# A change to a kernel

A Trainium2 kernel in raw Bass. Each change is traced through the code before it is run; then its result is given, and at the end why.

## The inputs

The reference program's inputs, by name, type and shape:

~~~text
x: float32 [4, 256, 256]
fside_BxS2xS2_0: float32 [4, 256, 256]
ctx_1024: float32 [4, 256, 128]
L0_attn_w_kv_a: float32 [256, 320]
L0_attn_q_a_gamma: float32 [192]
L0_attn_w_qb: float32 [192, 3072]
L0_attn_kv_a_gamma: float32 [64]
L0_attn_w_kvb: float32 [64, 4096]
L0_attn_w_o: float32 [2048, 256]
L0_ffn_router_w: float32 [32, 256]
L0_ffn_e_bias: float32 [32]
L0_ffn_W_gate: float32 [32, 256, 128]
L0_ffn_W_up: float32 [32, 256, 128]
L0_ffn_W_down: float32 [32, 128, 256]
L0_ffn_shared_gate: float32 [256, 256]
L0_ffn_shared_up: float32 [256, 256]
L0_ffn_shared_down: float32 [256, 256]
~~~

## The kernel

This version passes the check below. Parts that the changes do not touch are left out, as marked.

~~~python
from contextlib import ExitStack
import concourse.bass as bass
from concourse import mybir
ALU = mybir.AluOpType
ACT = mybir.ActivationFunctionType
AX = mybir.AxisListType
F32 = mybir.dt.float32
BF16 = mybir.dt.bfloat16
U32 = mybir.dt.uint32
P = 128
B, S, D = 4, 256, 256
NT = B * S // P
NJ = S // P
KD = D // P
NH, DN, DR, DV, QL, KL = 16, 128, 64, 128, 192, 64
DQK = KL + DR
# ... lines 17 to 22 stand in the diff
SLOTS = E * CAP
NS = SLOTS // P
XG = 4
NG_E = E // XG
XR = 64
NPAIR = E // 2
# ... lines 29 to 31 left out
MIXED = (5, 6, 7)
FINISH = ("combine", 0), ("mix", 5), ("combine", 1), ("mix", 6), ("combine", 2), ("combine", 3), ("mix", 7), (
    "combine", 4)
I = 128
WE = 2 * KD * I + D
NVEC = QL + KL + E
NFOLD = QL + 2 * KL + D
SM_SCALE = 1.0 / float(DN + DR) ** 0.5
# ... lines 40 to 52 stand in the diff
CROSS_AND_ROUTE = (
    ("x_stats", 0), ("x_norm", 2), ("x_T", 4), ("x_smooth", 2), ("x_scale", 1), ("x_back", 4),
    ("x_qscale", 1), ("x_round", 2), ("x_qT", 4), ("x_mm", 3), ("x_tanh", 1), ("x_gate", 1), ("x_smooth2", 2),
# ... lines 56 to 63 stand in the diff
FILL = (
    ("x_stats", ("r_groups", 2)), ("x_norm", ("r_best", 2)), ("x_T", ("r_choose", 2)),
# ... lines 66 to 74 left out
def plan():
# ... lines 76 to 83 stand in the diff
        places[at - 4].append(("ln1_stats", b))
        places[at - 2].append(("ln1_norm", b))
        for t in (2 * b, 2 * b + 1):
# ... lines 87 to 94 stand in the diff
        places[4 * NH * b + (WX_AT if b else WX_FIRST)].append(("wx", b))
        if b == B - 1:
            break
        at = 4 * NH * (b + 1) + Y_AT
# ... lines 99 to 105 left out
        for kind, gap in CROSS_AND_ROUTE:
            at += gap if b < B - 2 else min(gap, 3)
            if b == B - 2 and kind.startswith("scatter"):
                break
# ... lines 110 to 116 stand in the diff
            elif what == "scores":
                steps.append(("scores", hn))
            elif what == "norm" and hn >= 1:
                steps.append(("norm", hn - 1))
            elif what == "probsT" and hn >= 3:
# ... lines 122 to 131 stand in the diff
    steps += [("norm", NHU - 1), ("probsT", NHU - 3), ("y_first", 2 * b), ("probsT", NHU - 2),
              ("pv", NHU // 2 - 2), ("y_first", 2 * b + 1), ("probsT", NHU - 1)]
    steps += [step for step in left[:n] if step[0] != "r_logit"] + [("pv", NHU // 2 - 1), ("tail",)]
# ... lines 135 to 139 left out
    for kind, _ in CROSS_AND_ROUTE:
# ... lines 141 to 162 left out
    steps += [("gather", t) for t in range(NT) if t not in MIXED]
    steps += FINISH
    return steps
# ... lines 166 to 172 stand in the diff
    "s_gate": [("sg", 1)], "s_up": [("su", 1)], "s_down": [("sd", 1)],
# ... lines 174 to 176 left out
class Ring:
    def __init__(self, steps):
        self.at = {}
        filled, emptied, n = [0] * NBANK, [0] * NBANK, 0
        ring = list(range(NBANK))
        self.before_attention = None
        for step in steps:
            if step[0] == "attention":
# ... lines 185 to 201 stand in the diff
    y_dram = nc.dram_tensor("expert_out", (E * XR, D), F32, kind="Internal").ap()
    with ExitStack() as stack:
        def sb(name, shape, dt=F32):
            return stack.enter_context(nc.sbuf_tensor(name, shape, dt))
        def sem(name):
            return stack.enter_context(nc.semaphore(name))
        psum = stack.enter_context(nc.psum_tensor("psum", [P, NBANK, 512], F32))
        ps_pt = psum[:, BANK_PT, :]
        ps_o = psum[:, BANK_O, :]
        cst = sb("consts", [P, NCONST])
# ... lines 212 to 217 left out
        vec = sb("vectors", [P, NVEC])
        gam_q, gam_kv, bias_e = vec[:, 0:QL], vec[:, QL:QL + KL], vec[:, QL + KL:]
# ... lines 220 to 225 left out
        reg_b = sb("region_b", [P, 8192])
        reg_c = sb("region_c", [P, 4096])
        reg_g = sb("region_g", [P, 4096])
        reg_h = sb("region_h", [P, 4096])
# ... lines 230 to 242 stand in the diff
        def ybuf(g):
            o = (NS * D + g * 2 * D) % (NG_E * 2 * D)
            return reg_h[:, o:o + 2 * D]
# ... lines 246 to 254 left out
        def gate_up_of(e):
            return home(e)[:, 0:2 * KD * I].rearrange("p (k m) -> p k m", k=KD)
        def down_of(e):
# ... lines 258 to 264 stand in the diff
        act_s = reg_t[:, 1024:2048].rearrange("p (u k t) -> p u k t", u=2, k=2)
        th = reg_t[:, 2048:3072].rearrange("p (u q) -> p u q", u=4)
        hE = reg_r[:, 0:512].rearrange("p (u q) -> p u q", u=2)
        hET = reg_r[:, 512:1024].rearrange("p (u q) -> p u q", u=2)
        hn_f = reg_r[:, 0:512].rearrange("p (j d) -> p j d", j=NJ)
# ... lines 270 to 276 stand in the diff
        meta = reg_r[:, 1024 + NLATE:1024 + NLATE + 9 * NPAIR].rearrange("p (i m) -> p i m", i=NPAIR)
        wsel = reg_r[:, 1600:1600 + 5 * NPAIR].rearrange("p (m i) -> p m i", m=5)
        onehot = reg_b[:, 2048:8192].rearrange("p (i t) -> p i t", i=NPAIR)
        zeros = reg_g[:, 3584:4096]
        ssq = sb("sum_squares", [P, NT, 2])
# ... lines 282 to 289 stand in the diff
        stats = sb("bn_stats", [P, 2, 6])
        mv = sb("mean_var", [P, 3, NT, 2])
# ... lines 292 to 303 left out
        sc = sb("scores", [P, 3, NJ * E])
# ... lines 305 to 313 left out
        scat = sb("slot_scatter", [P, NT, TOPK], U32)
# ... lines 315 to 335 stand in the diff
        block = stack.enter_context(nc.Block())
        def c_(o, n):
            return cst[:, o:o + n]
        ident = c_(C_ID, P)
        masks = c_(C_MASK, 2 * P)
        def bank(item):
            return psum[:, ring.at[item][0], :]
        def wait_empty(eng, item):
            k, before, _, _ = ring.at[item]
            if before:
                eng.wait_ge(bank_emptied[k], before)
        def wait_filled(eng, item):
            k, _, filled, _ = ring.at[item]
            eng.wait_ge(bank_filled[k], filled)
        def wait_emptied(eng, item):
            k, _, _, after = ring.at[item]
            eng.wait_ge(bank_emptied[k], after)
        def fills(ins, item):
            ins.then_inc(bank_filled[ring.at[item][0]], 1)
        def empties(ins, item):
            ins.then_inc(bank_emptied[ring.at[item][0]], 1)
        step_no = {}
        for step in steps:
            kind = "ln" if step[0] in ("ln1_stats", "x_stats", "r_stats") else step[0]
            step_no[step] = sum(1 for k in step_no.values() if k[0] == kind), kind
# ... lines 361 to 386 stand in the diff
            sp.dma_start(cxT[:], ctx_t).then_inc(ld["cx"], 16)
            sp.dma_start(rwT[:], router_t).then_inc(ld["rw"], 16)
            sp.dma_start(shT[:], shared_t).then_inc(ld["sh"], 16)
            sp.wait_ge(sg["zeros_ready"], 1)
            xz = xp_dram.rearrange("(p a) d -> p (a d)", p=P)
# ... lines 392 to 409 stand in the diff
            sp.dma_start(late, consts[:, NCONST:NCONST + NLATE]).then_inc(ld["late"], 16)
            for b in range(B):
                sp.wait_ge(scattered[b], 16 * NJ * TOPK)
# ... lines 413 to 417 left out
            for side in range(2):
                sp.dma_start(meta[side * XR:side * XR + CAP], slots[side, :, :, W_TOK:]).then_inc(ld["meta"], 16)
            yv = y_dram.rearrange("(i p) d -> p i d", p=P)
            def store_outputs(i):
                wait_emptied(sp, ("dn", i))
                sp.dma_start(yv[:, 2 * i:2 * i + 2, :], ybuf(i).rearrange("p (i d) -> p i d", i=2)
                             ).then_inc(y_stored[i], 16)
            for e in range(NHOME, E):
                if (e - NHOME) % XG == 0:
                    wait_filled(sp, ("dn", (e - NHOME) // XG))
# ... lines 428 to 433 left out
            for i, (_, t) in enumerate(FINISH):
                sp.wait_ge(sg["combined"], i + 1)
                sp.dma_start(ov[:, t, :], xres[:, t, :]).then_inc(sg["out_stored"], 16)
            sp.wait_ge(sg["out_stored"], 16 * NT)
        @block.tensor
        def _(pe):
            def mm(out_, lhsT, rhs, first=True, last=True):
                return nc.tensor.matmul(out_, lhsT, rhs, start=first, stop=last)
# ... lines 442 to 445 left out
            def turn(out_, in_, idn=None):
                return nc.tensor.transpose(out_, in_, ident if idn is None else idn)
            def bf(item):
                return bank(item).bitcast(BF16)
            for step in steps:
                kind, a = step[0], step[1:]
                if kind == "setup":
                    pe.wait_ge(ld["consts"], 16)
                elif kind == "hT":
                    t, = a
                    pe.wait_ge(sg["h_ready"], nth("ln1_stats", t // NJ) + 1)
# ... lines 457 to 460 left out
                elif kind == "fused":
                    t, = a
                    if t == 0:
                        pe.wait_ge(ld["wkva"], 16)
# ... lines 465 to 470 left out
                elif kind == "latT":
                    t, = a
# ... lines 473 to 480 stand in the diff
                    wait_empty(pe, step)
                    for i in range(2):
                        w = folded(2 * p + i)
                        wkT = w[:, QL:QL + KL]
                        mm_halves(bank(step)[:, i * KL:(i + 1) * KL], w[:, 0:P], wkT)
                        mm(bank(step)[0:64, 128 + i * KL:128 + (i + 1) * KL], w[:, P:QL], wkT)
                    for i in range(2):
# ... lines 488 to 514 stand in the diff
                    b, n = hn // NH, hn % NH
# ... lines 516 to 530 stand in the diff
                    if hn >= 1:
# ... lines 532 to 535 left out
                elif kind == "pv":
# ... lines 537 to 539 left out
                    if pr % 2 == 0 and pr:
# ... lines 541 to 550 stand in the diff
                    pe.wait_ge(sg["exp_done"], NHU)
                    pe.wait_ge(sg["probsT_copied"], NHU)
                    pe.wait_ge(sg["heads_copied"], NHU // GH)
# ... lines 554 to 566 left out
                elif kind == "x_T":
                    b, = a
                    item = ("xT", b)
                    pe.wait_ge(sg["h_ready"], nth("x_stats", b) + 1)
# ... lines 571 to 576 left out
                elif kind == "x_back":
                    b, = a
                    for item, src in ((("xs", b), xsT), (("ws", b), wsT)):
                        if item[0] == "xs":
                            wait_emptied(pe, ("xT", b))
                        else:
                            pe.wait_ge(sg["scaledT_w"], b + 1)
# ... lines 584 to 589 left out
                elif kind == "x_qT":
                    b, = a
                    item = ("xqT", b)
                    if b == 0:
                        pe.wait_ge(sg["consts_ready"], 1)
                    pe.wait_ge(sg["q_ready"], b + 1)
# ... lines 596 to 736 left out
                elif kind == "mix":
                    t, = a
                    pe.wait_ge(sg["onehot_ready"], NPAIR)
                    wait_emptied(pe, ("dn", NG_E - 1))
                    wait_empty(pe, step)
                    c0 = MIXED.index(t) * P
# ... lines 743 to 753 left out
                elif kind == "down":
# ... lines 755 to 758 left out
                    for pair in range(XG // 2):
                        for side in range(2):
                            e = g * XG + 2 * pair + side
                            c0 = pair * P + side * XR
# ... lines 763 to 766 left out
        def _(act):
            def copy(out_, in_, scale=1.0):
                return nc.scalar.activation(out_, in_, ACT.Copy, scale=scale)
            for step in steps:
                kind, a = step[0], step[1:]
                if kind == "hT":
                    t, = a
                    wait_filled(act, step)
                    if t >= 2:
                        wait_filled(act, ("fused", t - 2))
                    empties(copy(hT_f[:, t % 2, :], bank(step)[:, 0:256]), step)
                elif kind == "fused":
                    t, = a
                    wait_filled(act, step)
                    if t >= 1:
                        act.wait_ge(sg["squares_ready"], t)
                        act.wait_ge(sg["lat_ready"], t)
# ... lines 784 to 789 left out
                elif kind == "latT":
                    t, = a
# ... lines 792 to 817 stand in the diff
                    pr = probs[:, hn % 4, :]
# ... lines 819 to 822 left out
                elif kind == "probsT" and a[0] % 2 != PT_DVE:
# ... lines 824 to 827 left out
                    copy(probsT[:, hn % 4, :], ps_pt[:, 0:384]).then_inc(sg["probsT_copied"], 1)
# ... lines 829 to 839 left out
                elif kind == "x_scale":
                    b, = a
                    act.wait_ge(sg["smooth_ready"], b + 1)
# ... lines 843 to 848 left out
                elif kind == "x_qscale":
                    b, = a
                    act.wait_ge(sg["inv_ready"], b + 1)
# ... lines 852 to 868 left out
                elif kind == "x_tanh":
                    b, = a
                    wait_emptied(act, ("h1", b))
                    nc.scalar.activation(gu[:, 2, :], gu[:, 0, :], ACT.Tanh, scale=0.5).then_inc(sg["gate_tanh"], 1)
# ... lines 873 to 939 left out
        def _(dve):
# ... lines 941 to 959 left out
            for step in steps:
                kind, a = step[0], step[1:]
                if kind == "setup":
                    v.memset(zeros, 0.0).then_inc(sg["zeros_ready"], 1)
                    link(v.memset(ones_bf[:], 1.0))
                elif kind == "ln1_stats":
                    b, = a
                    dve.wait_ge(ld[f"x{b}"], 16)
                    ln_stats(0, b)
                elif kind == "ln1_norm":
# ... lines 970 to 974 left out
                    if b == 0:
                        dve.wait_ge(ld["consts"], 16)
                        v.tensor_copy(id_bf[:], ident)
                        v.tensor_copy(tri_bf[:], c_(C_TRI, P)).then_inc(sg["consts_ready"], 1)
                elif kind == "latents":
                    t, = a
                    if t == 0:
                        dve.wait_ge(ld["vec"], 16)
                    dve.wait_ge(sg["rms_ready"], t + 1)
# ... lines 984 to 992 stand in the diff
                    kp = fused_s[:, QL + KL:QL + KL + DR]
                    o = (t % NJ) * DR
                    v.tensor_tensor(kr[:, 0, :], kp, c_(C_COS + o, DR), ALU.mult)
# ... lines 996 to 1026 stand in the diff
                    link(v.reciprocal(rsum[:, hn, :], sums[:, hn, :]))
                    pr = probs[:, hn % 4, :]
# ... lines 1029 to 1031 left out
                elif kind == "scores":
                    hn, = a
                    dve.wait_ge(sg["scores_ready"], hn + 1)
# ... lines 1035 to 1042 left out
                elif kind == "probsT":
                    hn, = a
                    if hn % 2 == PT_DVE:
# ... lines 1046 to 1048 left out
                        v.tensor_copy(probsT[:, hn % 4, :], ps_pt[:, 0:384]).then_inc(sg["probsT_copied"], 1)
                elif kind == "y_add":
# ... lines 1051 to 1054 left out
                    if t == NT - 1:
                        v.memset(xpT[:, :, SLOTS:], 0.0).then_inc(sg["padding_ready"], 1)
                elif kind == "wx":
                    b, = a
                    if b == 0:
                        dve.wait_ge(ld["fs"], 16)
                        dve.wait_ge(ld["cx"], 16)
# ... lines 1062 to 1112 left out
                    v.tensor_scalar(qb[:], qa, ROUND, ROUND, ALU.add, ALU.subtract).then_inc(sg["q_ready"], 1)
# ... lines 1114 to 1287 left out
                    empties(v.scalar_tensor_tensor(es[:, 1, :], es[:, 0, :], 1.0, bank(("sg", b)),
                                                   ALU.add, ALU.mult), ("sg", b))
# ... lines 1290 to 1320 left out
                elif kind == "slot_weights":
                    dve.wait_ge(ld["late"], 16)
                    dve.wait_ge(ld["meta"], 32)
# ... lines 1324 to 1330 left out
                elif kind == "onehot":
                    i, = a
                    if i == 0:
                        wait_filled(dve, ("dn", (SLOTS_A + SLOTS_B - 1) // XG))
                    v.tensor_scalar(onehot[:, i, :], late[:, NPAIR:], meta[:, i, 0:1], wsel[:, TOPK, i:i + 1],
                                    ALU.is_equal, ALU.mult).then_inc(sg["onehot_ready"], 1)
# ... lines 1337 to 1342 left out
                elif kind == "combine":
# ... lines 1344 to 1347 left out
                    for k in range(TOPK):
                        n = (t % 2) * TOPK + k
                        dve.wait_ge(gathered[n], 16 * (t // 2 + 1))
                        ins = v.scalar_tensor_tensor(xres[:, t, :], gbuf[:, n, :], wtok[:, t, k:k + 1],
# ... lines 1352 to 1356 left out
        def _(pool):
# ... lines 1358 to 1363 left out
            for step in steps:
                kind, a = step[0], step[1:]
                if kind == "setup":
# ... lines 1367 to 1375 stand in the diff
                    tt = slice(NJ * b, NJ * (b + 1))
                    pool.wait_ge(sg["ln_stats"], nth(*step) + 1)
# ... lines 1378 to 1380 left out
                elif kind == "fused":
                    t, = a
                    pool.wait_ge(sg["squares_ready"], t + 1)
                    link(g.tensor_scalar(weps[:, t, :], ssq[:, t, :], EPS_RMS, None, ALU.add))
# ... lines 1385 to 1395 stand in the diff
                    g.tensor_tensor(sm[:, b, 4:6], sm[:, b, 2:4], pos_half[:].broadcast_to([P, 2]), ALU.pow
                                    ).then_inc(sg["smooth_root"], 1)
# ... lines 1398 to 1419 left out
                elif kind == "gather":
                    t, = a
                    if t == 0:
                        pool.wait_ge(sg["gather_ready"], B)
# ... lines 1424 to 1427 left out
                    for k in range(TOPK):
                        n = (t % 2) * TOPK + k
                        g.indirect_dma_start(
                            out=gbuf[:, n, :], out_offset=None, in_=y_dram,
                            in_offset=bass.IndirectOffsetOnAxis(ap=gath[:, t, k:k + 1], axis=0),
# ... lines 1433 to 1439 stand in the diff
    c[:, C_TRI:C_TRI + P] = i[:, None] < i[None, :]
    freq = (1.0 / np.float32(10000.0) ** (np.arange(0, DR, 2, dtype=np.float32) / np.float32(DR))).astype(np.float32)
    for j in range(NJ):
        angle = (np.arange(P, dtype=np.float32) + np.float32(j * P))[:, None] * freq[None, :]
        cos, sin = np.cos(angle).astype(np.float32), np.sin(angle).astype(np.float32)
# ... lines 1445 to 1456 stand in the diff
    f = {n: np.asarray(a) for n, a in inputs.items()}
    wqb = f["L0_attn_w_qb"].reshape(QL, NH, DN + DR)
    wkvb = f["L0_attn_w_kvb"].reshape(KL, NH, 2 * DN)
    wo = f["L0_attn_w_o"].reshape(NH, P, D)
    fold = np.concatenate([wqb[:, :, 0:DN].transpose(2, 1, 0), wkvb[:, :, 0:DN].transpose(2, 1, 0),
                           wkvb[:, :, DN:].transpose(2, 1, 0), wo.transpose(1, 0, 2)], 2)
    tiled = lambda a, k: a.reshape((k, P) + a.shape[1:]).swapaxes(0, 1)
    gate, up, down = (f["L0_ffn_W_" + n] for n in ("gate", "up", "down"))
# ... lines 1465 to 1483 stand in the diff
    import numpy as _np
# ... lines 1485 to 1490 left out
    for name, a in given.items():
        arrays[f"in_{name}_dram"] = a
        args.append(nc.dram_tensor(f"in_{name}_dram", a.shape, _mybir.dt.from_np(a.dtype), kind="ExternalInput").ap())
    args.append(nc.dram_tensor("out_0_dram", (B, S, D), F32, kind="ExternalOutput").ap())
# ... lines 1495 to 1497 left out
~~~

## The check

Each version is built for the chip and then run in the instruction-level simulator with its race detector on. The run must end, and the outputs must be finite and agree with the reference within bounds. A version can fail by a data race, a semaphore race, a deadlock, NaN or inf, wrong values, a read of memory that it has not written, or a refusal by the build. The simulator fills memory that was never written with NaN and refuses most reads of bytes that still belong to an earlier tile.

## Change 1, to the kernel above

~~~diff
--- before.py
+++ after.py
@@ -17,6 +17,7 @@
 HC = 4
 GH = 4
 NHU = B * NH
+NCH = NHU // HC
 E, TOPK, NG, TKG = 32, 4, 8, 3
 EG = E // NG
 CAP = 40
@@ -40,13 +41,15 @@
 EPS_LN, EPS_RMS, EPS_Q, QMAX = 1e-5, 1e-6, 1e-6, 127.0
 ROUND = 12582912.0
 NOSLOT = 4096.0
-BANK_S, BANK_PT, BANK_O, BANK_Q, BANK_W = 0, 2, 3, 4, 5
+BANK_S, BANK_PT, BANK_O, BANK_R, BANK_W = 0, 2, 3, 4, 5
 NBANK = 8
 PT_DVE = 0
 C_ID, C_MASK, C_TRI, C_COS, C_SIN, C_I32, C_I8, C_SLOT0 = 0, 128, 384, 512, 640, 768, 800, 808
 C_TOKEN = 840
 NCONST = C_TOKEN + NT
+NROPE = 3 * S
 C_EXPERT, C_MIXED = NCONST, NCONST + NPAIR
+C_ROPE = C_MIXED + 128 * len(MIXED)
 NLATE = NPAIR + len(MIXED) * P
 SLOTS_A, SLOTS_B, SLOTS_C = 9, 10, 5
 NHOME = SLOTS_A + SLOTS_B + SLOTS_C
@@ -56,8 +59,8 @@
     ("x_scale2", 1), ("x_back2", 4), ("x_qscale2", 1), ("x_round2", 2), ("x_qT2", 4), ("x_mm2", 3),
     ("r_stats", 1), ("r_norm", 2), ("r_T", 4), ("r_logit", 3), ("r_groups", 1), ("r_best", 0),
     ("r_choose", 1), ("r_weights", 2), ("r_pos", 4), ("r_slots", 1)) + tuple((f"scatter{i}", 4) for i in range(NJ * TOPK))
-EVEN_SLOT = ("scores", 0, "norm", 1, "q", "probsT", 2, "qT", 3)
-ODD_SLOT = ("norm", "scores", "rope", 0, "probsT", 1, "pv", 2, 3)
+EVEN_SLOT = ("scores", 0, "norm", 1, "q_rope", "probsT", "rope", "q_latent", 2, 3)
+ODD_SLOT = ("norm", "scores", 0, "probsT", 1, "pv", 2, 3)
 Y_AT, WX_AT, WX_FIRST = 19, 55, 11
 PREP_AT = (4, 0), (5, 3), (6, 10), (7, 13)
 FRONT_AT, FRONT_GAPS, FRONT_NEXT = (6, 36, 50), (0, 2, 5, 8), 4
@@ -76,8 +79,7 @@
     places = [[] for _ in range(4 * NHU + 200)]
     steps = [("setup",), ("ln1_stats", 0), ("ln1_norm", 0), ("hT", 0), ("hT", 1), ("fused", 0), ("fused", 1),
              ("latents", 0), ("latents", 1), ("prepM", 0), ("latT", 0), ("prepM", 1), ("latT", 1),
-             ("q", 0, 0), ("rope", 0, 0), ("q", 1, 0), ("rope", 1, 0), ("prepM", 2), ("prepM", 3),
-             ("qT", 0, 0), ("qT", 1, 0), ("q", 0, 1), ("rope", 0, 1)]
+             ("q_rope", 0), ("rope", 0), ("q_latent", 0), ("prepM", 2), ("prepM", 3)]
     for p, at in PREP_AT:
         places[at].append(("prepM", p))
     for b, at in zip((1, 2, 3), FRONT_AT):
@@ -87,8 +89,6 @@
             for kind, gap in zip(("hT", "fused", "latents", "latT"), FRONT_GAPS):
                 places[at + gap].append((kind, t))
             at += FRONT_NEXT
-    units = [(NJ * b + j, c) for b in range(B) for c in range(NH // HC) for j in range(NJ)]
-    ahead = 3
     def late(kind, b):
         return ("scatter", b, int(kind[7:])) if kind.startswith("scatter") else (kind, b)
     for b in range(B):
@@ -110,7 +110,7 @@
             places[at].append(late(kind, b))
     steps += [("attention",)]
     for hn in range(NHU):
-        u = hn // 2 + ahead
+        u = hn // HC + 1
         for what in ODD_SLOT if hn % 2 else EVEN_SLOT:
             if what in (0, 1, 2, 3):
                 steps += places[4 * hn + what]
@@ -122,10 +122,8 @@
                 steps.append(("probsT", hn - 3))
             elif what == "pv" and hn >= 5:
                 steps.append(("pv", (hn - 5) // 2))
-            elif what in ("q", "rope") and u < len(units):
-                steps.append((what,) + units[u])
-            elif what == "qT" and u <= len(units):
-                steps.append(("qT",) + units[u - 1])
+            elif what in ("q_rope", "rope", "q_latent") and hn % HC < 2 and u < NCH:
+                steps.append((what, u))
     b = B - 1
     left = [step for place in places[4 * NHU:] for step in place]
     n = left.index(("r_groups", b - 1)) if ("r_groups", b - 1) in left else 0
@@ -166,7 +164,7 @@
 ITEMS = {
     "hT": [("hT", 1)], "fused": [("fused", 1)], "latT": [("latT", 1)],
     "prepM": [("prepM", 1)],
-    "q": [("q", 1)], "qT": [("qT", 1)], "y_first": [("y", 1)],
+    "q_rope": [("q_rope", 1), ("q_latent", 1)], "y_first": [("y", 1)],
     "x_T": [("xT", 1)], "x_back": [("xs", 1), ("ws", 1)], "x_qT": [("xqT", 1), ("xb", 1)],
     "x_mm": [("h1", 1)], "x_back2": [("as", 1)], "x_qT2": [("aqT", 1), ("wb", 1)], "x_mm2": [("h2", 1)],
     "r_T": [("h3T", 1)], "r_logit": [("logit", 1)], "r_pos": [("pos", 1)],
@@ -185,17 +183,17 @@
                 self.before_attention = list(emptied)
                 ring = list(range(BANK_W, NBANK))
             elif step[0] == "tail":
-                ring = list(range(NBANK))
+                ring, n = list(range(NBANK)), 0
             for name, empties in ITEMS.get(step[0], []):
-                if name == "q" and self.before_attention:
-                    k = BANK_Q
+                if name == "q_rope" and self.before_attention:
+                    k = BANK_R
                 else:
                     k = ring[n % len(ring)]
                     n += 1
                 self.at[(name,) + step[1:]] = (k, emptied[k], filled[k] + 1, emptied[k] + empties)
                 filled[k] += 1
                 emptied[k] += empties
-def decoder_layer(nc, x, w_kv_a, vectors, fold, rope0, rope1, fside_t, ctx_t, router_t, shared_t, experts, consts, out):
+def decoder_layer(nc, x, w_kv_a, vectors, fold, rope0, rope1, rope_t, fside_t, ctx_t, router_t, shared_t, experts, consts, out):
     steps = plan()
     ring = Ring(steps)
     xp_dram = nc.dram_tensor("expert_rows", (SLOTS, XW), F32, kind="Internal").ap()
@@ -230,13 +228,18 @@
         def folded(h):
             c, o = h // HC, (h % HC) * NFOLD
             return reg_b[:, o:o + NFOLD] if c == NH // HC - 1 else reg_a[:, c * HC * NFOLD + o:c * HC * NFOLD + o + NFOLD]
-        qT = reg_b[:, 4096:6144].rearrange("p (c h t) -> p c h t", c=2, h=HC)
+        tables = reg_b[:, 2304:3072]
+        cos_t = tables[:, 0:S].rearrange("p (o t) -> p o t", o=1).broadcast_to([P, 2, S])
+        sin_t = tables[:, S:].rearrange("p (o t) -> p o t", o=2)
+        qT = reg_b[:, 3072:5120].rearrange("p (c h t) -> p c h t", c=2, h=HC)
+        kT2 = reg_b[:, 5120:6144].rearrange("p (b m) -> p b m", b=B)
+        rp = reg_b[:, 6144:7168].rearrange("p (u o t) -> p u o t", u=2, o=2)
+        rx = reg_b[:, 7168:8192].rearrange("p (u o t) -> p u o t", u=2, o=2)
         wf0 = reg_c[:, 0:2048].rearrange("p (c m) -> p c m", c=NH // HC)
-        wf1 = reg_c[:, 2048:4096].rearrange("p (c m) -> p c m", c=NH // HC)
+        wf1 = reg_c[:, 2048:3072].rearrange("p (c m) -> p c m", c=NH // HC)
         oT = reg_g[:, :].rearrange("p (b i t) -> p b i t", b=2, i=NH // 2)
         xpT = reg_g[:, 0:KD * (SLOTS + XR - CAP)].rearrange("p (k s) -> p k s", k=KD)
-        kv = reg_h[:, 0:1024].rearrange("p (t m) -> p t m", t=NT)
-        kT = reg_h[:, 1024:2048].rearrange("p (b m) -> p b m", b=B)
+        kT = reg_h[:, 0:1024].rearrange("p (b m) -> p b m", b=B)
         qn0 = reg_h[:, 2048:3072].rearrange("p (t m) -> p t m", t=NT)
         qn1 = reg_h[:, 3072:4096].rearrange("p (t m) -> p t m", t=NT)
         rows = reg_h[:, 0:NS * D].rearrange("p (i d) -> p i d", i=NS)
@@ -258,7 +261,6 @@
             return home(e)[:, 2 * KD * I:WE]
         reg_t = sb("region_t", [P, 3072])
         reg_r = sb("region_r", [P, 2048])
-        wkva = reg_b[:, 6144:6784].rearrange("p (k n) -> p k n", k=KD)
         probs = reg_t[:, 0:1536].rearrange("p (u q) -> p u q", u=4)
         probsT = reg_t[:, 1536:3072].rearrange("p (u q) -> p u q", u=4)
         es = reg_t[:, 0:1024].rearrange("p (u q) -> p u q", u=2)
@@ -270,7 +272,7 @@
         hT_f = reg_r[:, 512:1024].rearrange("p (i m) -> p i m", i=2)
         fused_s = reg_r[:, 1024:1344]
         sq = reg_r[:, 1408:1664]
-        qn = reg_r[:, 1664:1664 + 2 * QL].rearrange("p (i m) -> p i m", i=2)
+        qn = reg_c[:, 3072:3072 + 2 * (QL + KL)].rearrange("p (i m) -> p i m", i=2)
         qa = reg_r[:, 0:1024].rearrange("p (i d) -> p i d", i=4)
         gu = reg_r[:, 1024:2048].rearrange("p (i d) -> p i d", i=4)
         late = reg_r[:, 1024:1024 + NLATE]
@@ -282,8 +284,8 @@
         rrms = sb("rrms", [P, NT, 2])
         weps = sb("rms_eps", [P, NT, 2])
         kr = sb("k_rope_tmp", [P, 2, DR])
-        qs = sb("q_chunk", [P, 2, HC * DQK])
-        qr = sb("q_rope_tmp", [P, 2, HC * DR])
+        wkva = sb("w_kv_a", [P, KD, QL + KL + DR])
+        kv = sb("kv", [P, NT, DR + KL + DR])
         nmax = sb("neg_max", [P, NHU, 2])
         sums = sb("prob_sums", [P, NHU, NJ])
         rsum = sb("prob_rsums", [P, NHU, NJ])
@@ -315,21 +317,22 @@
         gath = sb("slot_gather", [P, NT, TOPK], U32)
         wtok = sb("token_weights", [P, NT, TOPK])
         gbuf = reg_b[:, 0:2048].rearrange("p (n d) -> p n d", n=8)
-        ld = {k: sem("ld_" + k) for k in ("consts", "x0", "x1", "x2", "x3", "wkva", "vec", "fs", "cx", "rw", "sh", "late", "meta")}
+        ld = {k: sem("ld_" + k) for k in ("consts", "x0", "x1", "x2", "x3", "wkva", "vec", "fs", "cx", "rw", "sh", "late", "meta", "tables")}
         ld_fold = [sem(f"ld_fold{c}") for c in range(NH // HC)]
         ld_rope_cols = sem("ld_rope_cols")
         ld_experts = [sem(f"ld_experts{g}") for g in range(E // XG)]
         ld_rows = [sem(f"ld_rows{i}") for i in range(NS // 2)]
         bank_filled = [sem(f"bank_filled{k}") for k in range(NBANK)]
         bank_emptied = [sem(f"bank_emptied{k}") for k in range(NBANK)]
-        names = """consts_ready halves_ready zeros_ready tail_rows_zero padding_ready meta_zeroed onehot_ready
+        names = """consts_ready halves_ready zeros_ready padding_ready meta_zeroed onehot_ready
             ln_stats ln_rstd h_ready squares_ready rms_ready lat_ready
             scores_ready max_ready exp_done probs_normed probsT_done probsT_copied heads_done heads_copied
-            rope_parts rope_added ratio_ready smooth_root smooth_ready scaledT_w inv_ready q_ready gate_tanh
+            rope_added ratio_ready smooth_root smooth_ready scaledT_w inv_ready q_ready gate_tanh
             ratio2_ready smooth_root2 smooth_ready2 scaledT_a scaledT_c inv2_ready q2_ready
             chosen_ready weights_ready slots_ready gather_ready shared_tanh xp_zeroed expert_tanh combined out_stored
             dve_chain pool_chain""".split()
         sg = {n: sem(n) for n in names}
+        rope_moved = [[sem(f"rope_moved{i}_{h}") for h in range(HC)] for i in range(2)]
         scattered = [sem(f"scattered{b}") for b in range(B)]
         y_stored = [sem(f"y_stored{g}") for g in range(NG_E)]
         gathered = [sem(f"gathered{i}") for i in range(8)]
@@ -361,26 +364,37 @@
             step_no[step] = (kind, step_no[step][0])
         def nth(*step):
             return step_no[step][1]
-        q_order = [step for step in steps if step[0] == "qT"]
         @block.sync
         def _(sp):
             def load_expert(e):
                 sp.dma_start(home(e), experts[:, e]).then_inc(ld_experts[e // XG], 16)
+            def move_rope(u):
+                sp.wait_ge(sg["rope_added"], u + 1)
+                if u >= 2:
+                    sp.wait_ge(sg["scores_ready"], HC * (u - 1))
+                for h in range(HC):
+                    for half in range(2):
+                        o = (KL if h % 2 == 0 else 0) + half * DR // 2
+                        sp.dma_start(qT[o:o + DR // 2, u % 2, h, :], rp[h * DR // 2:(h + 1) * DR // 2, u % 2, half, :]
+                                     ).then_inc(rope_moved[u % 2][h], 16)
             def load_fold(c):
                 n = HC * NFOLD
                 dst = reg_b[:, 0:n] if c == NH // HC - 1 else reg_a[:, c * n:(c + 1) * n]
                 sp.dma_start(dst, fold[:, c]).then_inc(ld_fold[c], 16)
             sp.dma_start(xres[:, 0:2, :], x[:, 0:2]).then_inc(ld["x0"], 16)
             sp.dma_start(cst[:], consts[:, 0:NCONST]).then_inc(ld["consts"], 16)
-            sp.dma_start(wkva, w_kv_a).then_inc(ld["wkva"], 16)
+            sp.dma_start(wkva[:], w_kv_a).then_inc(ld["wkva"], 16)
             sp.dma_start(vec[:], vectors).then_inc(ld["vec"], 16)
             load_fold(0)
             sp.dma_start(wf0[:, :, HC * KL:], rope0).then_inc(ld_rope_cols, 16)
-            sp.dma_start(wf1[0:KL, :, HC * KL:], rope1).then_inc(ld_rope_cols, 16)
+            for side in range(2):
+                sp.dma_start(wf1[side * KL:(side + 1) * KL, :, 2 * KL:], rope1[side]).then_inc(ld_rope_cols, 16)
+            sp.dma_start(tables, rope_t).then_inc(ld["tables"], 16)
             load_fold(1)
             sp.dma_start(xres[:, 2:4, :], x[:, 2:4]).then_inc(ld["x1"], 16)
             load_fold(2)
             load_fold(3)
+            move_rope(0)
             sp.dma_start(xres[:, 4:6, :], x[:, 4:6]).then_inc(ld["x2"], 16)
             sp.dma_start(xres[:, 6:8, :], x[:, 6:8]).then_inc(ld["x3"], 16)
             sp.dma_start(fsT[:], fside_t).then_inc(ld["fs"], 16)
@@ -392,18 +406,21 @@
             n = SLOTS * XW // P // NZ
             for i in range(NZ):
                 sp.dma_start(xz[:, n * i:n * (i + 1)], zeros[:, 0:n]).then_inc(sg["xp_zeroed"], 16)
+            move_rope(1)
             for p in range(NH // 2):
                 wait_emptied(sp, ("prepM", p))
-            for e in range(SLOTS_A + 5):
+            early = list(range(SLOTS_A + 3))
+            for u in range(2, NCH):
+                move_rope(u)
+                if early:
+                    load_expert(early.pop(0))
+            for e in early:
                 load_expert(e)
-            wait_filled(sp, ("fused", NT - 1))
-            for e in range(SLOTS_A + 8, SLOTS_A + SLOTS_B):
-                load_expert(e)
-            wait_filled(sp, q_order[-1])
+            wait_filled(sp, ("q_latent", NCH - 1))
             for e in range(SLOTS_A + SLOTS_B, NHOME):
                 load_expert(e)
             sp.wait_ge(sg["scores_ready"], NHU)
-            for e in range(SLOTS_A + 5, SLOTS_A + 8):
+            for e in range(SLOTS_A + 3, SLOTS_A + SLOTS_B):
                 load_expert(e)
             wait_emptied(sp, ("h2", B - 1))
             sp.wait_ge(sg["meta_zeroed"], 1)
@@ -473,8 +490,9 @@
                     pe.wait_ge(sg["lat_ready"], t + 1)
                     wait_empty(pe, step)
                     turn(bank(step)[:, 0:P], qn[:, t % 2, 0:P])
-                    turn(bank(step)[:, P:2 * P], kv[:, t, :])
-                    fills(turn(bank(step)[0:64, 2 * P:3 * P], qn[:, t % 2, P:QL]), step)
+                    turn(bank(step)[:, P:2 * P], kv[:, t, DR:])
+                    turn(bank(step)[:, 3 * P:4 * P], kv[:, t, 0:KL + DR])
+                    fills(turn(bank(step)[:, 2 * P:3 * P], qn[:, t % 2, P:QL + KL]), step)
                 elif kind == "prepM":
                     p, = a
                     pe.wait_ge(ld_fold[2 * p // HC], 16)
@@ -488,27 +506,32 @@
                         w = folded(2 * p + i)
                         last = mm(bank(step)[i * KL:(i + 1) * KL, 256:512], w[:, QL + KL:QL + 2 * KL], w[:, QL + 2 * KL:])
                     fills(last, step)
-                elif kind == "q":
-                    t, c = a
-                    if t < NJ:
+                elif kind == "q_rope":
+                    u, = a
+                    b, c = u // (NH // HC), u % (NH // HC)
+                    if b == 0:
                         for p in range(HC * c // 2, HC * (c + 1) // 2):
                             wait_emptied(pe, ("prepM", p))
-                        pe.wait_ge(ld_rope_cols, 32)
-                    if nth(*step) == 0:
-                        pe.wait_ge(sg["tail_rows_zero"], 2)
-                    wait_emptied(pe, ("latT", t))
+                        pe.wait_ge(ld_rope_cols, 48)
+                    for j in range(NJ):
+                        wait_emptied(pe, ("latT", NJ * b + j))
+                    lat = ("q_latent", u)
                     wait_empty(pe, step)
-                    mm(bank(step), qn0[:, t, :], wf0[:, c, :], True, False)
-                    fills(mm(bank(step), qn1[:, t, :], wf1[:, c, :], False, True), step)
-                elif kind == "qT":
-                    u = nth(*step)
-                    pe.wait_ge(sg["rope_added"], u + 1)
-                    wait_empty(pe, step)
-                    for i in range(HC):
-                        last = turn(bank(step)[:, i * P:(i + 1) * P], qs[:, u % 2, i * P:(i + 1) * P])
-                    fills(last, step)
+                    wait_empty(pe, lat)
+                    q0 = qn0[:, NJ * b:NJ * (b + 1), :].rearrange("p j t -> p (j t)")
+                    q1 = qn1[:, NJ * b:NJ * (b + 1), :].rearrange("p j t -> p (j t)")
+                    for i, o in enumerate((bank(step), bank(lat))):
+                        for side in range(2):
+                            m0 = (1 - i) * HC * KL + side * P
+                            mm(o[:, side * S:(side + 1) * S], wf0[:, c, m0:m0 + P], q0, side == 0, False)
+                    for i, item in enumerate((step, lat)):
+                        m0 = (1 - i) * P
+                        for side in range(2):
+                            last = mm(bank(item)[:, side * S:(side + 1) * S], wf1[side * KL:(side + 1) * KL, c, m0:m0 + P],
+                                      q1[side * KL:(side + 1) * KL], False, side == 1)
+                        fills(last, item)
                 elif kind == "attention":
-                    for k in range(BANK_Q):
+                    for k in range(BANK_R):
                         pe.wait_ge(bank_emptied[k], ring.before_attention[k])
                 elif kind == "scores":
                     hn, = a
@@ -516,15 +539,17 @@
                     if n == 0:
                         for j in range(NJ):
                             wait_emptied(pe, ("latT", NJ * b + j))
-                    if n % HC == 0:
-                        for j in range(NJ):
-                            wait_emptied(pe, ("qT", NJ * b + j, n // HC))
+                    u = hn // HC
+                    if n % HC < 2:
+                        wait_emptied(pe, ("q_latent", u))
+                    pe.wait_ge(rope_moved[u % 2][n % HC], 32 * (u // 2 + 1))
                     if hn >= 2:
                         pe.wait_ge(sg["max_ready"], hn - 1)
                     o = psum[:, BANK_S + hn % 2, :]
                     q = qT[:, (hn // HC) % 2, n % HC, :]
-                    mm(o[:, 0:P], q[:, 0:P], kT[:, b, 0:P])
-                    mm(o[:, P:3 * P], q[:, P:2 * P], kT[:, b, :]).then_inc(sg["scores_ready"], 1)
+                    k = kT if n % 2 == 0 else kT2
+                    mm(o[:, 0:P], q[:, 0:P], k[:, b, 0:P])
+                    mm(o[:, P:3 * P], q[:, P:2 * P], k[:, b, :]).then_inc(sg["scores_ready"], 1)
                 elif kind == "probsT":
                     hn, = a
                     pe.wait_ge(sg["probs_normed"], hn + 1)
@@ -541,10 +566,10 @@
                         pe.wait_ge(sg["heads_copied"], pr // 2)
                     c0 = (pr % 2) * S
                     for i in range(2):
-                        mm(ps_o[i * KL:(i + 1) * KL, c0:c0 + S], kv[:, 2 * b, 0:KL],
+                        mm(ps_o[i * KL:(i + 1) * KL, c0:c0 + S], kv[:, 2 * b, DR:DR + KL],
                            probsT[:, (2 * pr + i) % 4, 0:2 * P], True, False)
                     for i in range(2):
-                        last = mm(ps_o[i * KL:(i + 1) * KL, c0 + P:c0 + S], kv[:, 2 * b + 1, 0:KL],
+                        last = mm(ps_o[i * KL:(i + 1) * KL, c0 + P:c0 + S], kv[:, 2 * b + 1, DR:DR + KL],
                                   probsT[:, (2 * pr + i) % 4, 2 * P:3 * P], False, True)
                     last.then_inc(sg["heads_done"], 1)
                 elif kind == "tail":
@@ -792,26 +817,17 @@
                     wait_filled(act, step)
                     copy(qn0[:, t, :], bank(step)[:, 0:P])
                     copy(kT[:, t // 2, (t % 2) * P:(t % 2 + 1) * P], bank(step)[:, P:2 * P])
-                    empties(copy(qn1[0:KL, t, :], bank(step)[0:64, 2 * P:3 * P]), step)
-                elif kind == "q":
-                    t, c = a
-                    u = nth(*step)
+                    copy(kT2[:, t // 2, (t % 2) * P:(t % 2 + 1) * P], bank(step)[:, 3 * P:4 * P])
+                    empties(copy(qn1[:, t, :], bank(step)[:, 2 * P:3 * P]), step)
+                elif kind == "q_latent":
+                    u, = a
                     wait_filled(act, step)
                     if u >= 2:
-                        wait_filled(act, q_order[u - 2])
-                    if u >= 2:
-                        act.wait_ge(sg["rope_added"], u - 1)
-                    empties(copy(qs[:, u % 2].rearrange("p (h two x) -> p two h x", h=HC, two=2),
-                                 bank(step).rearrange("p (two h x) -> p two h x", two=2, h=HC), SM_SCALE), step)
-                elif kind == "qT":
-                    t, c = a
-                    b = t // NJ
-                    wait_filled(act, step)
-                    C = (NH // HC) * b + c
-                    if C >= 2:
-                        act.wait_ge(sg["scores_ready"], HC * (C - 1))
-                    empties(copy(qT[:, C % 2, :, (t % 2) * P:(t % 2 + 1) * P],
-                                 bank(step).rearrange("p (h m) -> p h m", h=HC)), step)
+                        act.wait_ge(sg["scores_ready"], HC * (u - 1))
+                    for side in range(2):
+                        r = slice(side * KL, (side + 1) * KL)
+                        last = copy(qT[r, u % 2, side::2, :], bank(step)[r].rearrange("p (h t) -> p h t", h=2), SM_SCALE)
+                    empties(last, step)
                 elif kind == "scores":
                     hn, = a
                     act.wait_ge(sg["max_ready"], hn + 1)
@@ -984,9 +1000,11 @@
                     wait_emptied(dve, ("fused", t))
                     if t >= 2:
                         wait_filled(dve, ("latT", t - 2))
-                    v.scalar_tensor_tensor(qn[:, t % 2, :], fused_s[:, 0:QL], rrms[:, t, 0:1], gam_q,
+                    v.scalar_tensor_tensor(qn[:, t % 2, 0:QL], fused_s[:, 0:QL], rrms[:, t, 0:1], gam_q,
                                            ALU.mult, ALU.mult)
-                    v.scalar_tensor_tensor(kv[:, t, 0:KL], fused_s[:, QL:QL + KL], rrms[:, t, 1:2], gam_kv,
+                    v.scalar_tensor_tensor(qn[:, t % 2, QL:], fused_s[:, P:QL], rrms[:, t, 0:1], gam_q[:, P:QL],
+                                           ALU.mult, ALU.mult)
+                    v.scalar_tensor_tensor(kv[:, t, DR:DR + KL], fused_s[:, QL:QL + KL], rrms[:, t, 1:2], gam_kv,
                                            ALU.mult, ALU.mult)
                     if t >= 1:
                         dve.wait_ge(sg["lat_ready"], t)
@@ -996,31 +1014,29 @@
                     link(v.tensor_tensor(kr[:, 1, :].rearrange("p (two x) -> p two x", two=2)[:, ::-1, :],
                                          kp.rearrange("p (two x) -> p two x", two=2),
                                          c_(C_SIN + o, DR).rearrange("p (two x) -> p two x", two=2), ALU.mult))
-                    v.tensor_tensor(kv[:, t, KL:], kr[:, 0, :], kr[:, 1, :], ALU.add).then_inc(sg["lat_ready"], 1)
+                    v.tensor_tensor(kv[:, t, 0:DR], kr[:, 0, :], kr[:, 1, :], ALU.add)
+                    v.tensor_tensor(kv[:, t, DR + KL:], kr[:, 0, :], kr[:, 1, :], ALU.add).then_inc(sg["lat_ready"], 1)
                 elif kind == "prepM":
                     p, = a
                     wait_filled(dve, step)
                     pb = bank(step)
                     o = (p % 2) * 2 * KL
                     v.tensor_copy(wf0[:, p // 2, o:o + 2 * KL], pb[:, 0:128])
-                    v.tensor_copy(wf1[0:KL, p // 2, o:o + 2 * KL], pb[0:64, 128:256])
+                    r = slice((p % 2) * KL, (p % 2 + 1) * KL)
+                    v.tensor_copy(wf1[r, p // 2, 0:2 * KL], pb[0:64, 128:256])
                     empties(v.tensor_copy(w_mo[:, p, :], pb[:, 256:512]), step)
                 elif kind == "rope":
-                    t, c = a
-                    u = nth(*step)
-                    wait_emptied(dve, ("q",) + a)
+                    u, = a
+                    item = ("q_rope", u)
+                    if u == 0:
+                        dve.wait_ge(ld["tables"], 16)
+                    wait_filled(dve, item)
                     if u >= 2:
-                        dve.wait_ge(sg["rope_added"], u - 1)
-                    o = (t % NJ) * DR
-                    qp = qs[:, u % 2].rearrange("p (h m) -> p h m", h=HC)[:, :, KL:]
-                    v.tensor_tensor(
-                        qr[:, u % 2].rearrange("p (h two x) -> p h two x", h=HC, two=2)[:, :, ::-1, :],
-                        qp.rearrange("p h (two x) -> p h two x", two=2),
-                        c_(C_SIN + o, DR).rearrange("p (o two x) -> p o two x", o=1, two=2
-                                                    ).broadcast_to([P, HC, 2, DR // 2]), ALU.mult)
-                    v.tensor_tensor(qp, qp,
-                                    c_(C_COS + o, DR).rearrange("p (o x) -> p o x", o=1).broadcast_to([P, HC, DR]),
-                                    ALU.mult).then_inc(sg["rope_parts"], 1)
+                        for h in range(HC):
+                            dve.wait_ge(rope_moved[u % 2][h], 32 * (u // 2))
+                    q = bank(item).rearrange("p (o t) -> p o t", o=2)
+                    v.tensor_tensor(rx[:, u % 2, ::-1, :], q, sin_t, ALU.mult)
+                    empties(v.tensor_tensor(rp[:, u % 2], q, cos_t, ALU.mult), item)
                 elif kind == "norm":
                     hn, = a
                     dve.wait_ge(sg["exp_done"], hn + 1)
@@ -1367,9 +1383,6 @@
                     g.memset(neg_half[:], -0.5).then_inc(sg["halves_ready"], 1)
                     g.memset(pos_half[:], 0.5).then_inc(sg["halves_ready"], 1)
                     pool.wait_ge(sg["halves_ready"], 2)
-                    g.memset(reg_c[KL:P, 2048:4096], 0.0).then_inc(sg["tail_rows_zero"], 1)
-                    g.memset(reg_h[KL:P, 3072:4096], 0.0).then_inc(sg["tail_rows_zero"], 1)
-                    pool.wait_ge(sg["tail_rows_zero"], 2)
                 elif kind in ("ln1_stats", "x_stats", "r_stats"):
                     b, = a
                     tag = ("ln1_stats", "x_stats", "r_stats").index(kind)
@@ -1385,11 +1398,9 @@
                     g.tensor_tensor(rrms[:, t, :], weps[:, t, :], neg_half[:].broadcast_to([P, 2]), ALU.pow
                                     ).then_inc(sg["rms_ready"], 1)
                 elif kind == "rope":
-                    u = nth(*step)
-                    pool.wait_ge(sg["rope_parts"], u + 1)
-                    qp = qs[:, u % 2].rearrange("p (h m) -> p h m", h=HC)[:, :, KL:]
-                    g.tensor_tensor(qp, qp, qr[:, u % 2].rearrange("p (h x) -> p h x", h=HC), ALU.add
-                                    ).then_inc(sg["rope_added"], 1)
+                    u, = a
+                    wait_emptied(pool, ("q_rope", u))
+                    g.tensor_tensor(rp[:, u % 2], rp[:, u % 2], rx[:, u % 2], ALU.add).then_inc(sg["rope_added"], 1)
                 elif kind == "x_T":
                     b, = a
                     pool.wait_ge(sg["ratio_ready"], b + 1)
@@ -1433,7 +1444,7 @@
                             bounds_check=E * XR - 1, oob_is_err=False).then_inc(gathered[n], 16)
 def shape_constants():
     import numpy as np
-    c = np.zeros((P, NCONST + NLATE), np.float32)
+    c = np.zeros((P, NCONST + NLATE + NROPE), np.float32)
     i = np.arange(P)
     c[:, C_ID:C_ID + P] = np.eye(P)
     c[:, C_MASK + P:C_MASK + 2 * P] = np.where(i[None, :] > i[:, None], -1e30, 0.0)
@@ -1445,12 +1456,15 @@
         o = j * DR
         c[:, C_COS + o:C_COS + o + DR] = np.concatenate([cos, cos], 1)
         c[:, C_SIN + o:C_SIN + o + DR] = np.concatenate([sin, -sin], 1)
+    angle = (np.arange(S, dtype=np.float32)[None, :] * freq[:, None]).astype(np.float32)
+    cos, sin = (np.tile(f(angle).astype(np.float32) * np.float32(SM_SCALE), (HC, 1)) for f in (np.cos, np.sin))
+    c[:, C_ROPE:] = np.concatenate([cos, sin, -sin], 1)
     c[:, C_I32:C_I32 + E] = np.arange(E)
     c[:, C_I8:C_I8 + NG] = np.arange(NG)
     c[:, C_SLOT0:C_SLOT0 + E] = np.arange(E) * CAP
     c[:, C_TOKEN:C_TOKEN + NT] = np.arange(NT)[None, :] * P + i[:, None]
     c[:, C_EXPERT:C_EXPERT + NPAIR] = 2 * np.arange(NPAIR)[None, :] + i[:, None] // XR
-    c[:, C_MIXED:] = np.concatenate([np.arange(t * P, (t + 1) * P) for t in MIXED])
+    c[:, C_MIXED:C_ROPE] = np.concatenate([np.arange(t * P, (t + 1) * P) for t in MIXED])
     return c
 def laid_out(inputs):
     import numpy as np
@@ -1465,19 +1479,22 @@
     gate_up = np.concatenate([gate, up], 2).reshape(E, KD, P, 2 * I).transpose(2, 0, 1, 3).reshape(P, E, 2 * KD * I)
     shared = [tiled(f["L0_ffn_shared_" + n].T, KD) for n in ("gate", "up", "down")]
     vectors = np.concatenate([f["L0_attn_q_a_gamma"], f["L0_attn_kv_a_gamma"], f["L0_ffn_e_bias"]])
+    rope = wqb[:, :, DN:].reshape(QL, NH // HC, HC, 2, DR // 2).swapaxes(2, 3).reshape(QL, NH // HC, HC * DR)
+    c = shape_constants()
     given = {
         "x": tiled(f["x"].reshape(B * S, D), NT),
         "w_kv_a": tiled(f["L0_attn_w_kv_a"], KD),
         "vectors": np.broadcast_to(vectors[None], (P, NVEC)),
         "fold": fold.reshape(P, NH // HC, HC * NFOLD),
-        "rope0": wqb[0:P, :, DN:].reshape(P, NH // HC, HC * DR),
-        "rope1": wqb[P:, :, DN:].reshape(KL, NH // HC, HC * DR),
+        "rope0": rope[0:P],
+        "rope1": rope[P:].reshape(KL, NH // HC, 2, P).transpose(2, 0, 1, 3),
+        "rope_t": c[:, C_ROPE:],
         "fside_t": f["fside_BxS2xS2_0"].reshape(B, D, KD, P).transpose(3, 0, 2, 1).reshape(P, B, 2 * D),
         "ctx_t": f["ctx_1024"].transpose(2, 0, 1),
         "router_t": tiled(f["L0_ffn_router_w"].T, KD),
         "shared_t": np.stack(shared, 1),
         "experts": np.concatenate([gate_up, down.transpose(1, 0, 2)], 2),
-        "consts": shape_constants(),
+        "consts": c[:, 0:C_ROPE],
     }
     return {n: np.ascontiguousarray(a) for n, a in given.items()}
 def kernel(**inputs):
~~~

### Trace

1. The hunks, in order.
 - Constants: `NCH` = 16, `BANK_Q` becomes `BANK_R` (bank 4), `NROPE` = 768, `C_ROPE`.
 - Plan: `q`/`rope`/`qT` per (tile, chunk) become `q_rope`/`rope`/`q_latent` per chunk u, 0..15.
 - Ring: `q_rope` and `q_latent` are items with one emptying each; `tail` resets n.
 - Regions: `tables`, `qT`, `kT2`, `rp`, `rx` in reg_b; `wf1` shrinks; `qn` moves to reg_c; `wkva` and `kv` get own tensors; `kT` moves.
 - Semaphores: `rope_moved[2][4]`, `ld["tables"]`; `rope_parts` and `tail_rows_zero` go.
 - sync: `move_rope`, new expert load order.
 - PE: latT gains a turn; `q_rope`; scores; pv. ACT: latT copies, `q_latent`. DVE: latents, prepM, rope. Pool: rope. Host: tables and permuted rope columns.

2. Region map in reg_b. NFOLD = 192+128+256 = 576, so fold chunk 3 takes 0:2304. `tables` 2304:3072, `qT` 3072:5120 (2*4*256 = 2048), `kT2` 5120:6144 (4*256), `rp` 6144:7168, `rx` 7168:8192. These are disjoint. `gbuf` 0:2048 and `onehot` 2048:8192 come later: `onehot` waits on a `dn` fill, long after attention; gbuf's gather comes after `gather_ready`. Is any expert home in reg_b? The home lines are left out; WE = 768 words, and SLOTS_A, B, C = 9, 10, 5. 9*768 = 6912 = 3*2304, which is reg_a's fold chunks 0 to 2. 10*768 = 7680 and 5*768 = 3840 fit reg_b (8192) and reg_c (4096). So homes 0..8 are reg_a, 9..18 reg_b, 19..23 reg_c.

3. Early loads: `early = list(range(SLOTS_A + 3))` is experts 0..11. Experts 9..11 take reg_b 0:2304, exactly the fold chunk 3, if homes start at column 0. 3*768 = 2304, the start of `tables`. The load follows the wait on every `prepM` emptied, and fold's readers are PE prepM matmuls, completed before DVE emptied. Experts 12..18 start at 2304 and load after `scores_ready` reaches NHU. By then tables (DVE rope), rp and rx (Pool, moved by DMA) must be finished: scores for the last chunk waited on `rope_moved`, which follows `rope_added` 16. qT and kT2 are read by the scores matmuls themselves. This closes. Experts 19..23 in reg_c load after `wait_filled(sp, ("q_latent", NCH - 1))`: readers of wf0 and wf1 are PE; `qn` at reg_c 3072:3584 is read by latT turns, earlier in PE order. The wait sees the last matmul of u=15, and matmuls complete in order. DVE writes of qn precede latT. This closes.

4. `qn` = 3072 + 2*256 = 3584 columns, inside reg_c's 4096; `wf1` 2048:3072 is [4 chunks, 256]. `wf0` is [4, 512]: HC*KL = 256 latent plus 256 rope. Load of `wf1[side*KL.., :, 2*KL:]` fills 128:256; prepM writes 0:128. Width matches rope1's 128. Semaphore 3*16 = 48 matches `pe.wait_ge(ld_rope_cols, 48)`.

5. `prepM`: `r = slice((p % 2)*KL, ...)`, `v.tensor_copy(wf1[r, p // 2, 0:2*KL], pb[0:64, 128:256])`. For p odd the output starts at partition 64 with input at 0, a copy between quadrants; one input, lanes 64 wide. The existing kernel moved data in such a manner only on PE outputs (`bank(step)[i * KL:...]`); the Trainium skill's VectorE page treats start quadrants of input and output as separate state, so an output at another start is contemplated. Only the two-SBUF-input case is refused; this has one PSUM input. Head layout: p in the chunk gives heads 2*(p%2)+i. wf0 columns 0:256 hold heads 0..3 latent; wf1 side 0 holds heads 0, 1, side 1 heads 2, 3.

6. `q_rope` matmuls. i=0: o = q_rope bank, m0 = 256 + side*128, rope columns. i=1: latents, m0 = side*128. Contraction over 128 q0 rows, N=256, out [128,256] at side*256. start is `side == 0`: the first matmul in each bank clears bits over the 2 KiB bank; side 1 finds its bits clear and overwrites. Then the tail: `wf1[side*KL:(side+1)*KL, c, m0:m0+P]` with m0 = 128 for rope, 0 for latent, K=64 at partitions 0 or 64, accumulating. Do row tiles collide? Side 0 at rows 0..63 writes bank columns 0:256 of `item`, side 1 at rows 64..127 writes columns 256:512 of the same bank, back to back. The PSUM page of the Trainium skill says two TensorE writes from different row tiles into one bank × quadrant raise a collision.

7. Does that rule bite in this check? It is a hardware rule on concurrent row tiles. The order here is rope side 0, rope side 1, latent side 0, latent side 1: adjacent matmuls from row groups 0-1 and 2-3 into one bank, with nothing between. In the kernel before the change, `mm(out, qn1, wf1)` used full rows with zeroed tails. In `prepM` matmuls `w[:, P:QL]` have all 128 rows of contraction, outputs split by columns. The simulator runs PE instructions in order on one queue; the check names a PSUM bank conflict among data races, so a detector that models row tiles would catch it. A detector that orders same-engine matmuls would not. Scores contract over 128 partitions too.

8. qn1's contents: latT turns `qn[:, t%2, P:QL+KL]`, 128 columns, giving rows 0..63 = q tail, 64..127 = its copy, because latents write `qn[.., QL:]` from `fused_s[:, P:QL]` (64 columns) with `gam_q[:, P:QL]`. Each side reads the same tail. Correct.

9. Heads and partitions. Latent output partition within side = (head in pair)*64 + k, columns side*S + t... m0+P columns are two heads, so partitions 0..63 are head 2*side, 64..127 head 2*side+1. But ACT's `q_latent`: `r` = partitions side*KL.., `copy(qT[r, u%2, side::2, :], bank[r] as (h t))`: side 0 partitions hold heads 0 and 2 (columns h=0,1), side 1 heads 1 and 3. Even heads have latent at 0..63, odd at 64..127. `move_rope`: o = KL for even h, 0 for odd. Consistent. `kT` = turn of `kv[:, DR:]` = latent then rope; `kT2` = `kv[:, 0:128]` = rope then latent. Scores choose kT for even n. Consistent.

10. Rope: host column order is (half, head, 32), side 0 = first halves of four heads, side 1 = second halves. Bank columns 0:S are half 0, S: half 1. rx[half reversed] = q*sin_t, with sin_t = (sin, -sin): rx[1] = q0*sin, rx[0] = -q1*sin. rp = q*cos + rx. Correct. Scale is in the tables. Partition h*32 + x; `rp[h*32:(h+1)*32, .., half]` to qT rows o + half*32. Correct.

11. Semaphores. rope u: DVE waits `rope_moved` 32*(u//2) per head; parity u%2 receives 32 per chunk (two DMAs). For u=2: 32, u=14: 224. Scores wait 32*(u//2+1). A later DMA on the same semaphore starts after `rope_added` u+1, which itself follows the DVE wait for the full count. Closed. SP waits `scores_ready` >= HC*(u-1): u=2 waits 4, readers of slot 0 finished. ACT waits likewise. `rx` at u+2 against Pool's read at u: covered through rope_moved. The DVE `rx` write to Pool read: `empties` sits on the second op only; in-order DVE completion, and Pool waits on the emptied count. Existing code does so with `rope_parts`.

12. Deadlock. SP: `move_rope(0)` precedes loads of x2, x3, fs; its producers need fold 0, rope, tables, x0, all earlier. `move_rope(1)` follows `zeros_ready`. u=1 is computed at hn=0,1. Slots: hn=0 gives q_rope, rope, q_latent of u=1 and hn=2 has hn%4=2, so none; hn=1 is ODD_SLOT, without them. prepM(2), (3) precede chunk 1 in the prologue. prepM 4,5 sit at places 4, 5 and 6, 7 at 6, 7; chunk 2 comes at hn=4, places 16+. Next `wait_emptied prepM` on SP precedes move_rope(2). Batch 1 latT: FRONT_AT[0]=6, second tile ends 6+4+8 = 18; u=4 at hn=12, place 48. Fine. Batch 3: 50+4+8, with `at` drawn from FRONT_AT (6, 36, 50); u=12 at place 176. Fine.

13. Bank emptying: q_latent takes a ring bank from 5..7 while q_rope holds bank 4. PE waits both at `q_rope`; the ring counts q_latent in order at the `q_rope` step. ACT empties at its own step, soon after. An item filled later needing that bank is served after q_latent in plan order. `step_no` and `nth` for removed kinds are unused. BANK_R before attention: q_rope 0 uses ring banks, covered by `before_attention` range(4), and bank 4 carries emptied counts.

14. SBUF growth: wkva 640 words, kv 8*192 = 1536 words, less qs 2*512 and qr 2*256 = 1536; net +640 words = 2560 bytes plus nothing else. The full total has lines left out. Semaphores: +8 rope_moved, +1 tables, −2: about 130.

15. Remaining access: rows 64.. of wf1 zeroing is gone; all 128 rows are now written before q_rope (prepM emptied, 48). `kv` in pv reads `DR:DR+KL`, the latent. Forecast: every buffer and count closes; the riskiest access is the adjacent K=64 matmuls at rows 0 and 64 into one bank, held only by PE queue order, which the Trainium skill calls insufficient on silicon. Whether the detector treats one queue's matmuls as ordered decides it; a pass is the likelier result, with a bank conflict next.

Verdict before the run: it passes the check (chance of passing: 66 in 100).

### Result

The version failed with a data race.

~~~text
PsumBankConflict: PSUM bank conflict (core 0): PE WRITE(psum) and the earlier PE WRITE(psum) both use PSUM bank 0, partitions 0-31, and nothing orders them: the earlier instruction is PE instruction #37 and engine PE is only synchronized with PE instructions through #32. PSUM collision: two Tensor Engine matmuls from different row tiles (stationary operands at SBUF partitions 0 and 64, tiling mode 64x128) write the same PSUM bank quadrant (partitions 0-127 and 0-127) without ordering. The PE array runs different row tiles of one tiling mode concurrently; on trn2 this is NRT error 1004 (PSUM_COLLISION) at 4 or more fp32 columns per matmul and silently wrong sums at 1-2 columns.
Prior Instruction I-386 :  PE Matmult out=[dt.float32@psum_set:[[4096, 128], [1, 256]]] in=[dt.float32@region_h_set+3072:[[4096, 64], [1, 256]], dt.float32@region_c_set+2176:[[4096, 64], [1, 128]]] start_tensor_calc=False stop_tensor_calc=False tile_size=(64, 128) tile_position=(0, 0) 
Current Instruction I-387 :  PE Matmult out=[dt.float32@psum_set+256:[[4096, 128], [1, 256]]] in=[dt.float32@region_h_set+265216:[[4096, 64], [1, 256]], dt.float32@region_c_set+264320:[[4096, 64], [1, 128]]] start_tensor_calc=False stop_tensor_calc=True tile_size=(64, 128) tile_position=(64, 0)  update:S[bank_filled0]++1
~~~

## Trying a fix

Step 6 already found this fault: I-386 and I-387 are the rope item's side 0 and side 1 tails from `wf1`, at stationary partitions 0 and 64, both writing bank 0 unordered. The latent pair repeats it. Each item needs its own row tile, not each side.

~~~diff
--- before.py
+++ after.py
@@ -388,6 +388,5 @@
             load_fold(0)
             sp.dma_start(wf0[:, :, HC * KL:], rope0).then_inc(ld_rope_cols, 16)
-            for side in range(2):
-                sp.dma_start(wf1[side * KL:(side + 1) * KL, :, 2 * KL:], rope1[side]).then_inc(ld_rope_cols, 16)
+            sp.dma_start(wf1[KL:P, :, :], rope1).then_inc(ld_rope_cols, 16)
             sp.dma_start(tables, rope_t).then_inc(ld["tables"], 16)
             load_fold(1)
@@ -513,5 +512,5 @@
                         for p in range(HC * c // 2, HC * (c + 1) // 2):
                             wait_emptied(pe, ("prepM", p))
-                        pe.wait_ge(ld_rope_cols, 48)
+                        pe.wait_ge(ld_rope_cols, 32)
                     for j in range(NJ):
                         wait_emptied(pe, ("latT", NJ * b + j))
@@ -526,8 +525,8 @@
                             mm(o[:, side * S:(side + 1) * S], wf0[:, c, m0:m0 + P], q0, side == 0, False)
                     for i, item in enumerate((step, lat)):
-                        m0 = (1 - i) * P
+                        r = slice((1 - i) * KL, (2 - i) * KL)
                         for side in range(2):
-                            last = mm(bank(item)[:, side * S:(side + 1) * S], wf1[side * KL:(side + 1) * KL, c, m0:m0 + P],
-                                      q1[side * KL:(side + 1) * KL], False, side == 1)
+                            last = mm(bank(item)[:, side * S:(side + 1) * S], wf1[r, c, side * P:(side + 1) * P],
+                                      q1[r], False, side == 1)
                         fills(last, item)
                 elif kind == "attention":
@@ -1023,6 +1022,5 @@
                     o = (p % 2) * 2 * KL
                     v.tensor_copy(wf0[:, p // 2, o:o + 2 * KL], pb[:, 0:128])
-                    r = slice((p % 2) * KL, (p % 2 + 1) * KL)
-                    v.tensor_copy(wf1[r, p // 2, 0:2 * KL], pb[0:64, 128:256])
+                    v.tensor_copy(wf1[0:KL, p // 2, o:o + 2 * KL], pb[0:64, 128:256])
                     empties(v.tensor_copy(w_mo[:, p, :], pb[:, 256:512]), step)
                 elif kind == "rope":
@@ -1488,5 +1486,5 @@
         "fold": fold.reshape(P, NH // HC, HC * NFOLD),
         "rope0": rope[0:P],
-        "rope1": rope[P:].reshape(KL, NH // HC, 2, P).transpose(2, 0, 1, 3),
+        "rope1": rope[P:],
         "rope_t": c[:, C_ROPE:],
         "fside_t": f["fside_BxS2xS2_0"].reshape(B, D, KD, P).transpose(3, 0, 2, 1).reshape(P, B, 2 * D),
~~~

Rope tails now use only rows 64 to 127 and latent tails only rows 0 to 63, so neither bank receives tails from two row tiles within a group. Reuse waits for emptying. `wf1` keeps 256 columns per chunk, `qn1` holds the same tail in both halves, and two rope loads give 32. The remaining risk is a later fault in `rope_moved`, the expert loads or bank order that the early stop hid; a pass is likelier. Chance of passing: 76 in 100.

The patched version passed the check.

The run confirms that the patched program passes the check; it was not run on a chip. The patch cures the fault, giving up the alternation of row tiles within an item. "Each item needs its own row tile" is too strong: one shared tile, or a wait between the two sides, would also do. No printed place in the patched version repeats the slip; the left-out matmuls cannot be checked by reading. No hunk was tested alone.

## Why change 1 failed

The deciding rule is in the message and on the Trainium skill's PSUM page: different row tiles may not access one bank at the same time, and software must synchronize them. Queue order alone is no such synchronization. Before the change, the second `q` matmul contracted all 128 rows of `qn1` and `wf1`, with zeros in partitions 64 to 127, so no second row tile existed. A chip would be harmed: the skill page measured error 1004 for such writes at four or more fp32 columns, and these have 256.

The trace in hindsight. Step 6 had the cause: "back to back. The PSUM page of the Trainium skill says two TensorE writes from different row tiles into one bank × quadrant raise a collision." Step 7 set it aside by supposing a detector that "orders same-engine matmuls", and step 15 leaned on "PE queue order" while admitting that the rule calls it insufficient. Step 7 also says that the check names a PSUM bank conflict among data races; the check's text names only a data race, and it is the result that files the conflict under it.

Step 15 also says every buffer closes, which contradicts step 6. Step 14's semaphore changes are right, 8 `rope_moved` and `ld["tables"]` less two names, a net of 7; its total of "about 130" is loose, since the printed declarations come to 122. Step 5 took the copy from partitions 0:64 to 64:128 as allowed. `q_rope` waits for `prepM` 1 to be emptied, so that copy had run before the failing matmul and no fault was reported for it, but its values were never compared. The patched version no longer has it: it reads `pb[0:64, 128:256]` and writes `wf1[0:KL]`.

Step 12 misreads `PREP_AT`, whose pairs are (p, place): `prepM` 4 to 7 sit at places 0, 3, 10 and 13, still ahead of chunks 2 and 3. It also puts u=1 at "hn=0,1", though all of its steps fall at hn=0.

To carry over. When contractions of fewer than 128 rows start at different partitions, list the stationary start partition and the PSUM bank for each pair of matmuls, adjacent or not, that has no synchronization between them: different row tiles of one tiling mode into one bank quadrant need a synchronization, which PE program order does not give.
